# A change to a kernel

A Trainium2 kernel in raw Bass. Each change is traced through the code before it is run; then its result is given, and at the end why.

## The inputs

From the reference program:

~~~python
kernel_name = 'mk_decoder_preln_d2_seqx_r4_bd7a96'
~~~

The reference program's inputs, by name, type and shape:

~~~text
x: float32 [16, 256, 256]
ctx_1024: float32 [16, 77, 256]
mask_Bx1xSxS2_ff0: float32 [16, 1, 256, 77]
mask_SxS2_ik0: int32 [256, 77]
L0_attn_Wq: float32 [256, 256]
L0_attn_Wk: float32 [256, 256]
L0_attn_Wv: float32 [256, 256]
L0_attn_Wo: float32 [256, 256]
L0_attn_bo: float32 [256]
L0_xattn_wq: float32 [256, 16, 16]
L0_xattn_wk: float32 [256, 16, 16]
L0_xattn_wv: float32 [256, 16, 16]
L0_xattn_wo: float32 [16, 16, 256]
L0_ffn_gate_w: float32 [16, 256]
L0_ffn_w1: float32 [16, 256, 512]
L0_ffn_w2: float32 [16, 512, 256]
L1_attn_Wq: float32 [512, 256]
L1_attn_Wkv_down: float32 [64, 256]
L1_attn_Wk_up: float32 [512, 64]
L1_attn_Wv_up: float32 [512, 64]
L1_attn_Wo: float32 [256, 512]
L1_xattn_Wq: float32 [256, 256]
L1_xattn_bq: float32 [256]
L1_xattn_Wk: float32 [256, 256]
L1_xattn_bk: float32 [256]
L1_xattn_Wv: float32 [256, 256]
L1_xattn_bv: float32 [256]
L1_xattn_Wo: float32 [256, 256]
L1_xattn_bo: float32 [256]
L1_ffn_w_gate: float32 [768, 256]
L1_ffn_w_up: float32 [768, 256]
L1_ffn_w_down: float32 [256, 768]
~~~

## The kernel

This version passes the check below. Parts that the changes do not touch are left out, as marked.

~~~python
import numpy as np
import concourse.bass as bass
from concourse import mybir
from collections import namedtuple
from contextlib import ExitStack
F32 = mybir.dt.float32
BF16 = mybir.dt.bfloat16
I32 = mybir.dt.int32
U32 = mybir.dt.uint32
I16 = mybir.dt.int16
U16 = mybir.dt.uint16
ALU = mybir.AluOpType
ACT = mybir.ActivationFunctionType
AX = mybir.AxisListType
RMAX = bass.bass_isa.ReduceOp.max
B, S, D = 16, 256, 256
S2 = 77
H, HD = 16, 16
T = 512
NT = T // 128
NB = T // S
NG = B * S // T
# ... lines 23 to 29 left out
FC = FF1 // 128
BLK = 32
LN_EPS = 1e-5
DEN_EPS = 1e-5
QMAX = 32767.0
WMAX = 7.0
def signals(nc, ctx, names):
    return namedtuple("Signals", names)(*[ctx.enter_context(nc.semaphore(name)) for name in names.split()])
def clear(nc, q):
    numbers = sorted(s.num for s in q)
    while numbers:
        run = 1
        while run < len(numbers) and numbers[run] == numbers[0] + run:
            run += 1
        nc.gpsimd.sem_clear(range(numbers[0], numbers[0] + run))
        numbers = numbers[run:]
    nc.all_engine_barrier()
# ... lines 47 to 52 left out
        sb = lambda name, shape: ctx.enter_context(nc.sbuf_tensor(f"{tag}_{name}", shape, F32))
# ... lines 54 to 59 left out
    def vector(self, v, q, src, n, tiles=range(NT), before=None):
        self.moments(v, q, src, n, tiles, before)
        self.scale(v, q, src, n, tiles)
    def moments(self, v, q, src, n, tiles=range(NT), before=None):
        before = NT * n if before is None else before
# ... lines 65 to 72 left out
    def scale(self, v, q, src, n, tiles=range(NT)):
# ... lines 74 to 77 left out
    def gpsimd(self, g, q, n, tiles=range(NT)):
# ... lines 79 to 81 left out
    def tensor(self, p, q, n, banks, ident, before=None):
        before = NT * n if before is None else before
# ... lines 84 to 96 left out
    for base, mult, pattern, op in conditions:
# ... lines 98 to 103 left out
def layer0(nc, ctx, c, io, dr):
    st = ExitStack()
    with st:
        def sb(name, shape, dt=F32):
            return st.enter_context(nc.sbuf_tensor("a_" + name, shape, dt))
        P = c.banks
        ident = c.ident[:, :]
# ... lines 111 to 122 left out
        before = sb("before", [128, 128], BF16)
# ... lines 124 to 127 left out
        xin = sb("xin", [128, NT, D])
# ... lines 129 to 151 left out
        at = c.wgT[:, :, :].rearrange("p c n -> p (c n)")[:, 0:NT * D].rearrange("p (j n) -> p j n", j=NT)
# ... lines 153 to 168 left out
        top = sb("top", [128, NT, 8])
# ... lines 170 to 194 left out
        x_rows = io["x"].rearrange("(i j p) n -> i p j n", p=128, j=NT)
# ... lines 196 to 250 left out
        NDVE, NROUTER, NPOOL = 7, 20, 23
        with nc.Block() as block:
# ... lines 253 to 390 left out
            def _(p):
# ... lines 392 to 394 left out
                def scores(i, w):
# ... lines 396 to 401 left out
                    for e in range(2):
                        for k in range(2):
                            cols = slice(S * b + 128 * k, S * b + 128 * k + 128)
# ... lines 405 to 824 left out
            def _(v):
# ... lines 826 to 894 left out
                def router_steps(i, done):
                    steps = [NROUTER * i + done]
                    def step(ins):
                        ins.then_inc(q.router, 1)
                        steps[0] += 1
                        v.wait_ge(q.router, steps[0])
                    return step
                def choose(i):
# ... lines 903 to 913 left out
                    step = router_steps(i, 0)
# ... lines 915 to 921 left out
                def count_ranks(i):
                    step = router_steps(i, 3)
# ... lines 924 to 931 left out
                def weigh(i):
                    step = router_steps(i, 7)
# ... lines 934 to 1025 left out
def share(nc, ctx, c):
    room = ctx.enter_context(nc.sbuf_tensor("shared", [128, 10240], F32))
    c.expert_w = [room[:, 2048 * k:2048 * k + 2048] for k in range(3)]
    c.expert_x = room[:, 6144:10240]
    c.arrived = signals(nc, ctx, "ew0 ew1 ew2 ex0 ex1 ex2 first0 first1 first2 first3 first4")
    c.first = (c.arrived.first0, c.arrived.first1, c.arrived.first2, c.arrived.first3, c.arrived.first4)
    def part(at, shape, dt=F32):
        n = int(np.prod(shape))
        v = c.expert_x[:, at:at + n]
        v = v if dt == F32 else v.bitcast(dt)
        return v.rearrange("p (a b) -> p a b", a=shape[0])
# ... lines 1037 to 1046 left out
    pre["slot"] = [ctx.enter_context(nc.sbuf_tensor(f"slot_{k}", [128, TOPK * NT], I32)) for k in range(2)]
    pre["wt"] = [ctx.enter_context(nc.sbuf_tensor(f"wt_{k}", [128, TOPK * NT], F32)) for k in range(2)]
    for n in ("bq", "bk", "bv"):
        pre[n] = ctx.enter_context(nc.sbuf_tensor("second_" + n, [128, 2], F32))
    c.second = pre
    c.second_signals = signals(nc, ctx, "c_w slot0_in slot1_in x0_in x1_in c_ctx_in")
def load_expert(s, c, io, e):
    k = e % 3
    done = (c.arrived.ew0, c.arrived.ew1, c.arrived.ew2)[k]
# ... lines 1056 to 1068 left out
def load_second_projections(s, c, io):
    pre, done = c.second, c.second_signals.c_w
    s.dma_start(pre["wqn"], io["L1_attn_Wq"].rearrange("(m p) n -> p m n", p=128)).then_inc(done, 16)
    s.dma_start(pre["won"], io["L1_attn_Wo"].rearrange("(m p) n -> p m n", p=128)).then_inc(done, 16)
def load_second_weights(s, c, io):
    pre, done = c.second, c.second_signals.c_w
# ... lines 1075 to 1085 left out
def fetch_second(s, c, dr, i):
    pre, sq, k = c.second, c.second_signals, i % 2
# ... lines 1088 to 1091 left out
def fetch_second_context(s, c, io, i):
    cols = io["ctxT"].rearrange("(i b) (c p) k -> i p c b k", b=NB, p=128)
    for u in range(2):
        s.dma_start(c.second["ctxT"][:, u, :, :], cols[i][:, u]).then_inc(c.second_signals.c_ctx_in, 16)
def experts(nc, ctx, c, io, dr):
    st = ExitStack()
    with st:
        def sb(name, shape, dt=F32):
            return st.enter_context(nc.sbuf_tensor("b_" + name, shape, dt))
        P = c.banks
        ident = c.ident[:, :]
        RT = CAP // 128
# ... lines 1104 to 1107 left out
        X = [slots_of(c, k) for k in range(3)]
# ... lines 1109 to 1111 left out
        W = [sb(f"w_rows_{k}", [128, FF1 * D // 128 // BLK, BLK]) for k in range(3)]
# ... lines 1113 to 1116 left out
        out_rows = dr["slots_out"].rearrange("(e j p) d -> e p j d", p=128, j=RT)
# ... lines 1118 to 1124 left out
            def _(s):
                for k, (name, r) in enumerate((("L1_ffn_w_up", FC), ("L1_ffn_w_gate", FC), ("L1_ffn_w_down", D // 128))):
                    s.dma_start(W[k][:, :, :].rearrange("p a b -> p (a b)").rearrange("p (r n) -> p r n", r=r),
                                io[name].rearrange("(r p) n -> p r n", p=128)).then_inc(q.w_in, 16)
                for e in range(E):
                    if e + 3 < E:
                        s.wait_ge(q.xT_psum, RT * (e + 1))
                        load_slots(s, c, dr, e + 3)
                    if e < E - 1:
                        s.wait_ge(q.y_ready, RT * (e + 1))
                        s.dma_start(out_rows[e], Y[e % 2][:, :, :]).then_inc(left[e % 2], 16)
                    if e + 3 < E:
                        load_expert(s, c, io, e + 3)
                    if e == E - 3:
                        load_second_projections(s, c, io)
                    if e == E - 2:
                        s.wait_ge(q.xT_psum, RT * E)
                        fetch_second(s, c, dr, 0)
                        load_second_weights(s, c, io)
                        fetch_second(s, c, dr, 1)
                        fetch_second_context(s, c, io, 0)
                for j in range(RT):
                    s.wait_ge(q.y_ready, RT * (E - 1) + j + 1)
                    s.dma_start(out_rows[E - 1][:, j, :], Y[(E - 1) % 2][:, j, :]).then_inc(left[(E - 1) % 2], 16)
                s.wait_ge(left[0], 16 * (E // 2))
                s.wait_ge(left[1], 16 * (E // 2 - 1 + RT))
# ... lines 1151 to 1212 left out
            def _(a):
                for e in range(E):
                    for n in range(HN):
                        m, f = n // 4, n % 4
                        a.wait_ge(q.g_psum, HN * e + n + 1)
                        a.activation(G[e % 2][:, f, HC * m:HC * m + HC], P[2 + n % 2][:, 0:HC], ACT.Gelu).then_inc(q.g_ready, 1)
                    if 1 <= e <= 3:
                        for m in range(NTURN):
                            a.wait_ge(q.wt_psum, NTURN * (e - 1) + m + 1)
                            a.activation(WT[e - 1][:, 512 * m:512 * m + 512], P[7][:, :], ACT.Copy).then_inc(q.wt_ready, 1)
# ... lines 1223 to 1267 left out
def layer1(nc, ctx, c, io, dr):
    st = ExitStack()
    with st:
        def sb(name, shape, dt=F32):
            return st.enter_context(nc.sbuf_tensor("c_" + name, shape, dt))
        P = c.banks
        ident = c.ident[:, :]
# ... lines 1275 to 1289 left out
        slot, wt, xin = pre["slot"], pre["wt"], pre["xin"]
# ... lines 1291 to 1301 left out
        hT = sb("hT", [128, 2, T])
# ... lines 1303 to 1321 left out
        amax = sb("amax", [128, 1])
# ... lines 1323 to 1327 left out
        sq = c.second_signals
# ... lines 1329 to 1358 left out
        after = {name: n for units in UNITS.values() for name, _, n in units}
        def bank(name, i):
            return P[5 + place[name, i][0]]
        def room(e, name, i):
# ... lines 1363 to 1376 left out
        with nc.Block() as block:
            @block.sync
            def _(s):
                for g in range(-2, NG + 3):
                    if there(g - 2):
                        wait_kept(s, "xout0", g - 2)
                        wait_kept(s, "xout1", g - 2)
                        s.dma_start(x5_rows[g - 2], x5[:, :, :]).then_inc(q.stored, 16)
                    if g >= 1 and there(g):
                        wait_full(s, "xv", g - 1)
                        fetch_second_context(s, c, io, g)
                    if there(g + 4):
                        s.wait_ge(q.mixed, 2 * NT * (g + 3))
                        fetch_second(s, c, dr, g + 4)
                s.wait_ge(q.stored, 16 * NG)
# ... lines 1392 to 1617 left out
            def _(a):
                a.wait_ge(q.absorb_psum, 2)
                for u in range(2):
                    for e in range(2):
                        a.activation(wa[:, u, :, e, :], P[2 * u + e][:, 0:NP * LR].rearrange("p (m r) -> p m r", m=NP), ACT.Copy,
                                     scale=HD1 ** -0.5).then_inc(q.absorb_kept, 1)
# ... lines 1624 to 1707 left out
            def _(v):
# ... lines 1709 to 1728 left out
                def mix(i, k):
# ... lines 1730 to 1732 left out
                    for j in range(NT):
                        if k:
                            v.wait_ge(q.mixed, 2 * NT * i + j + 1)
                        v.scalar_tensor_tensor(x3[i % 3][:, j, :], rows[i % 2][:, k, j, :], wt[i % 2][:, NT * k + j:NT * k + j + 1],
                                               x3[i % 3][:, j, :] if k else xin[i % 2][:, j, :], ALU.mult, ALU.add).then_inc(q.mixed, 1)
                def moments(n, i, x):
# ... lines 1739 to 1746 left out
                    v.tensor_scalar(ve[n][:, :], mv[n][:, :, 1], LN_EPS, None, ALU.add).then_inc(var_s[n], 1)
                def shifts(n, i):
                    v.wait_ge(rstd_s[n], i + 1)
                    v.scalar_tensor_tensor(shift[n][:, :], mv[n][:, :, 0], -1.0, rstd[n][:, :], ALU.mult, ALU.mult).then_inc(shift_s[n], 1)
                def normalise(n, i, x):
# ... lines 1752 to 1754 left out
                    for j in range(NT):
                        v.tensor_scalar(h[n][:, j, :], x[:, j, :], mv[n][:, j, 0:1], rstd[n][:, j:j + 1],
                                        ALU.subtract, ALU.mult).then_inc(h_s[n], 1)
                def add_heads(i, b):
# ... lines 1759 to 1761 left out
                    v.tensor_tensor(x4[i % 2][:, own, :], bank(name, i)[:, :].rearrange("p (j n) -> p j n", j=2), x3[i % 3][:, own, :],
                                    ALU.add).then_inc(freed(name, i), 1)
                def penalties(i):
# ... lines 1765 to 1768 left out
                    for b in range(NB):
                        x = v.tensor_tensor(pen2[:, b, :, :], bcast(row[:, b, :], 1, NB), keep[:, :, :], ALU.mult)
# ... lines 1771 to 1776 left out
                    v.tensor_tensor(pen2[:, :, :, :], pen2[:, :, :, :], bcast(pen[:, :, :], 1, NB), ALU.add).then_inc(q.kept_dve, 1)
                def masked(i):
                    wait_full(v, "xs", i)
                    v.tensor_tensor(L[:, :, :].rearrange("p (b r) k -> p b r k", b=NB),
                                    bank("xs", i)[:, 0:NT * S2].rearrange("p (b r k) -> p b r k", b=NB, r=2),
                                    bcast(keep[:, :, :], 1, NB), ALU.mult).then_inc(freed("xs", i), 1)
                    wait_kept(v, "xs", i)
                    v.wait_ge(q.kept_dve, 2 * i + 2)
                    v.tensor_tensor(L[:, :, :], L[:, :, :], pen2[:, :, :, :].rearrange("p b r k -> p (b r) k"), ALU.add).then_inc(q.L_ready, 1)
                    v.wait_ge(q.L_ready, i + 1)
                    v.tensor_reduce(xmax[:, :], L[:, :, :], AX.X, ALU.max, negate=True).then_inc(q.xmax_ready, 1)
                def add_context(i):
                    v.wait_ge(q.xe_ready, NT * (i + 1))
                    v.reciprocal(xr[:, :], xsum[:, :]).then_inc(q.xr_ready, 1)
# ... lines 1791 to 1794 left out
                    for b in range(NB):
                        name = f"xout{b}"
                        wait_full(v, name, i)
                        for j in range(2):
                            x = v.scalar_tensor_tensor(x5[:, 2 * b + j, :], bank(name, i)[:, D * j:D * j + D], xr[:, 2 * b + j:2 * b + j + 1],
                                                       x4[i % 2][:, 2 * b + j, :], ALU.mult, ALU.add)
                            x.then_inc(freed(name, i), 1)
                def largest(i):
                    v.wait_ge(h_s[2], NT * (i + 1))
                    v.tensor_reduce(amax[:, :], h[2][:, :, :].rearrange("p j n -> p (j n)"), AX.X, ALU.max, apply_absolute_value=True).then_inc(q.amax_part, 1)
                    v.wait_ge(q.amax_part, i + 1)
                    v.tensor_tensor(c.amax[:, :], c.amax[:, :], amax[:, :], ALU.max).then_inc(q.amax_ready, 1)
                for t in range(FIRST, LAST):
# ... lines 1808 to 1826 left out
                    if s == 5 and behind:
                        wait_full(v, "vo", g - 1)
                        v.tensor_tensor(vo[:, :, :], bank("vo", g - 1)[0:S2, :].rearrange("p (b n) -> p b n", b=NB), bcast(bo[0:S2, :], 1, NB),
                                        ALU.add).then_inc(freed("vo", g - 1), 1)
                    if s == 7 and behind:
                        masked(g - 1)
                    if 0 <= t - 1 < NG * NS:
# ... lines 1834 to 1841 left out
                        moments(2, g - 2, x5)
                    if s == 3 and behind:
                        wait_kept(v, "project0", g - 1)
                        wait_kept(v, "project1", g - 1)
                        moments(1, g - 1, x4[(g - 1) % 2])
                    if s == 4 and late:
                        largest(g - 2)
                    if s == 5 and early:
                        mix(g + 2, 0)
                    if s == 6 and early:
                        mix(g + 2, 1)
                    if s == 7 and early:
                        v.wait_ge(q.mixed, 2 * NT * (g + 3))
                        moments(0, g + 2, x3[(g + 2) % 3])
        clear(nc, q)
        clear(nc, sq)
def feed_forward(nc, ctx, c, io, dr, out):
    st = ExitStack()
    with st:
# ... lines 1861 to 2132 stand in the diff
    ctx = ExitStack()
    with ctx:
        c = Common()
        c.banks = [ctx.enter_context(nc.psum_tensor(f"bank{k}", [128, 512], F32)) for k in range(8)]
        c.scattered = ctx.enter_context(nc.semaphore("scattered"))
        c.gathered = ctx.enter_context(nc.semaphore("gathered"))
        c.ident = ctx.enter_context(nc.sbuf_tensor("ident", [128, 128], F32))
        with ExitStack() as once:
            q = signals(nc, once, "ident_made")
            with nc.Block() as block:
                @block.gpsimd
                def _(g):
                    g.memset(c.ident[:, :], 0.0).then_inc(q.ident_made, 1)
                    g.wait_ge(q.ident_made, 1)
                    g.affine_select(out=c.ident[:, :], in_=c.ident[:, :], pattern=[[-1, 128]], base=0, channel_multiplier=1,
                                    compare_op=ALU.not_equal, fill=1.0).then_inc(q.ident_made, 1)
            clear(nc, q)
        c.wuT = ctx.enter_context(nc.sbuf_tensor("wuT", [128, 2, FF1], F32))
        c.wgT = ctx.enter_context(nc.sbuf_tensor("wgT", [128, 2, FF1], F32))
        c.wdT = ctx.enter_context(nc.sbuf_tensor("wdT", [128, FC, D], F32))
        c.hT_all = ctx.enter_context(nc.sbuf_tensor("hT_all", [128, 2, B * S], F32))
        c.amax = ctx.enter_context(nc.sbuf_tensor("amax_all", [128, 1], F32))
        with ExitStack() as layers:
            share(nc, layers, c)
            layer0(nc, ctx, c, io, dr)
            experts(nc, ctx, c, io, dr)
            layer1(nc, ctx, c, io, dr)
        feed_forward(nc, ctx, c, io, dr, out)
def kernel(**inputs):
# ... lines 2162 to 2167 left out
    lay["x"] = t["x"].reshape(B * S, D)
    lay["ctxT"] = t["ctx_1024"].transpose(0, 2, 1)
    lay["mask_Bx1xSxS2_ff0"] = t["mask_Bx1xSxS2_ff0"].reshape(B * S, S2)
    del lay["ctx_1024"]
    for k in ("L0_attn_Wq", "L0_attn_Wk", "L0_attn_Wv", "L0_attn_Wo", "L0_ffn_gate_w",
              "L1_attn_Wkv_down", "L1_attn_Wo", "L1_xattn_Wq"):
        lay[k] = t[k].T
# ... lines 2175 to 2179 left out
    for k, v in lay.items():
        arrays[k] = _np.ascontiguousarray(v)
        io[k] = nc.dram_tensor(k, v.shape, _mybir.dt.from_np(v.dtype), kind="ExternalInput").ap()
    f32, i32 = _mybir.dt.float32, _mybir.dt.int32
    dr = {}
    for k, shape, dt in (("x_a", (B * S, D), f32), ("x_c", (B * S, D), f32), ("slots_in", (SLOTS, D), f32),
                         ("slots_out", (SLOTS, D), f32), ("slot_g", (NG, 128, TOPK * NT), i32),
                         ("wt", (NG, 128, TOPK * NT), f32)):
        dr[k] = nc.dram_tensor("t_" + k, shape, dt, kind="Internal").ap()
    out = nc.dram_tensor("out", (B * S, D), f32, kind="ExternalOutput").ap()
    program(nc, io, dr, out)
    r = _run(nc, [arrays], core_ids=[0])
    return r.results[0]["out"].reshape(B, S, D)
~~~

## The check

Each version is built for the chip and then run in the instruction-level simulator with its race detector on. The run must end, and the outputs must be finite and agree with the reference within bounds. A version can fail by a data race, a semaphore race, a deadlock, NaN or inf, wrong values, a read of memory that it has not written, or a refusal by the build. The simulator fills memory that was never written with NaN and refuses most reads of bytes that still belong to an earlier tile.

## Change 1, to the kernel above

~~~diff
--- before.py
+++ after.py
@@ -1861,272 +1861,288 @@
         def sb(name, shape, dt=F32):
             return st.enter_context(nc.sbuf_tensor("d_" + name, shape, dt))
         P = c.banks
-        ident = c.ident[:, :]
         NTOK = B * S
-        wuT, wgT, wdT = c.wuT, c.wgT, c.wdT
+        NU = NG * FC
+        NTILE = NU // 2
+        W = 2 * T
+        wuT, wgT, wdT, hT = c.wuT, c.wgT, c.wdT, c.hT_all
         raw = sb("raw", [128, FC, NTOK])
-        mx = sb("mx", [128, 1])
-        amx = sb("amx", [128, 1])
-        pcur = sb("pcur", [128, 8])
-        gmx = [sb(f"gmx_{n}", [128, 1]) for n in range(2)]
-        cur = sb("cur", [128, 4 * FC])
-        cur1 = sb("cur1", [128, 1])
-        scale = {k: sb("scale_" + k, [128, 1]) for k in "xugao"}
-        inv = {k: sb("inv_" + k, [128, 1]) for k in "xugao"}
+        NOWN = 13
+        up = sb("up", [128, NOWN * W])
+        cur = {k: sb("cur_" + k, [128, n]) for k, n in (("g", NU), ("u", NU), ("a", NTILE), ("o", NTILE))}
+        top = {k: sb("top_" + k, [128, 1]) for k in "guao"}
+        top["x"] = c.amax
+        gmx = {k: sb("gmx_" + k, [128, 1]) for k in "xguao"}
+        scale = {k: sb("scale_" + k, [128, 1]) for k in "xguao"}
+        inv = {k: sb("inv_" + k, [128, 1]) for k in "xguao"}
         unit = {k: sb("unit_" + k, [128, 1]) for k in "ao"}
-        def make_scales(*kinds, zeroed=(mx,)):
-            with ExitStack() as once:
-                q = signals(nc, once, "all_max scale_steps")
-                with nc.Block() as block:
-                    @block.gpsimd
-                    def _(g):
-                        for n, (k, src, unit, factors) in enumerate(kinds):
-                            g.partition_all_reduce(gmx[n][:, :], src[:, :], 128, RMAX).then_inc(q.all_max, 1)
-                    @block.vector
-                    def _(v):
-                        steps = [0]
-                        def step(ins):
-                            ins.then_inc(q.scale_steps, 1)
-                            steps[0] += 1
-                            v.wait_ge(q.scale_steps, steps[0])
-                        for n, (k, src, unit, factors) in enumerate(kinds):
-                            if unit is not None:
-                                step(v.tensor_scalar(unit[:, :], factors[0], factors[1], None, ALU.mult))
-                            v.wait_ge(q.all_max, n + 1)
-                            if unit is not None:
-                                step(v.tensor_scalar(gmx[n][:, :], gmx[n][:, :], unit[:, :], None, ALU.mult))
-                            step(v.tensor_scalar(scale[k][:, :], gmx[n][:, :], 1.0 / QMAX, 1e-12, ALU.mult, ALU.max))
-                            step(v.reciprocal(inv[k][:, :], scale[k][:, :]))
-                            if unit is not None:
-                                step(v.tensor_scalar(inv[k][:, :], inv[k][:, :], unit[:, :], None, ALU.mult))
-                        for m in zeroed:
-                            v.memset(m[:, :], 0.0)
-                clear(nc, q)
-        def quantise_input():
-            with ExitStack() as once:
-                q = signals(nc, once, "xi_ready xq_ready")
-                xi = raw[:, 0:1, :].bitcast(I16)
-                with nc.Block() as block:
-                    @block.scalar
-                    def _(a):
-                        part = xi[:, 0, 0:NTOK]
-                        a.activation(part, c.hT_all[:, 0, :], ACT.Copy, scale=inv["x"][:, :]).then_inc(q.xi_ready, 1)
-                        a.wait_ge(q.xi_ready, 1)
-                        a.activation(c.hT_all[:, 0, :], part, ACT.Copy, scale=scale["x"][:, :])
-                    @block.vector
-                    def _(v):
-                        part = xi[:, 0, NTOK:2 * NTOK]
-                        v.tensor_scalar(part, c.hT_all[:, 1, :], inv["x"][:, :], None, ALU.mult).then_inc(q.xq_ready, 1)
-                        v.wait_ge(q.xq_ready, 1)
-                        v.tensor_scalar(c.hT_all[:, 1, :], part, scale["x"][:, :], None, ALU.mult)
-                clear(nc, q)
-        TP = T // 2
-        NPC = 8
-        def carve(tiles, width):
-            room = c.hT_all[:, :, :].rearrange("p c t -> p (c t)")
-            at, out = 0, {}
-            for k, dt in tiles:
-                words = FC * width // (1 if dt == F32 else 2)
-                part = room[:, at:at + words]
-                out[k] = (part if dt == F32 else part.bitcast(dt)).rearrange("p (f t) -> p f t", f=FC)
-                at += words
-            assert at <= 2 * B * S
-            return out
-        K = 4
-        def bank_magnitude(v, n, ready, done):
-            v.wait_ge(ready, n + 1)
-            v.tensor_reduce(cur[:, n:n + 1], P[n % 8][:, :], AX.X, ALU.max, apply_absolute_value=True).then_inc(done, 1)
-        def running(v, src, count, part, into, total, done):
-            v.wait_ge(part, count)
-            v.tensor_reduce(cur1[:, :], src[:, 0:count], AX.X, ALU.max).then_inc(total, 1)
-            v.wait_ge(total, 1)
-            v.tensor_tensor(into[:, :], into[:, :], cur1[:, :], ALU.max).then_inc(done, 1)
-        def products(p, i, wT, cur_ready, r_psum):
-            for n in range(K * FC):
-                k, f = n // FC, n % FC
-                if n >= 8:
-                    p.wait_ge(cur_ready, n - 7)
-                for u in range(2):
-                    t = p.matmul(P[n % 8][:, :], wT[:, u, 128 * f:128 * f + 128], c.hT_all[:, u, bass.ts(K * i + k, T)],
-                                 start=(u == 0), stop=(u == 1))
-                t.then_inc(r_psum, 1)
-        def keep_product(a, i, n, r_psum, raw_ready):
-            a.wait_ge(r_psum, n + 1)
-            a.activation(raw[:, n % FC, bass.ts(K * i + n // FC, T)], P[n % 8][:, :], ACT.Copy).then_inc(raw_ready, 1)
-        make_scales(("x", c.amax, None, None))
-        quantise_input()
-        with ExitStack() as once:
-            q = signals(nc, once, "g_psum_d graw_ready gcur_ready gcur_total gcur_done")
-            with nc.Fori(0, NG // K) as i:
-                with nc.Block() as block:
-                    @block.vector
-                    def _(v):
-                        for n in range(K * FC):
-                            bank_magnitude(v, n, q.graw_ready, q.gcur_ready)
-                        running(v, cur, K * FC, q.gcur_ready, mx, q.gcur_total, q.gcur_done)
-                    @block.tensor
-                    def _(p):
-                        products(p, i, wgT, q.gcur_ready, q.g_psum_d)
-                    @block.scalar
-                    def _(a):
-                        for n in range(K * FC):
-                            keep_product(a, i, n, q.g_psum_d, q.graw_ready)
-                clear(nc, q)
-        make_scales(("g", mx, None, None), zeroed=(mx, amx))
-        gi = sb("gate_int", [128, FC, NTOK], I16)
-        with ExitStack() as once:
-            q = signals(nc, once, "u_psum_d uraw_ready ucur_ready ucur_total ucur_done gi_ready sig_ready sq_ready sq1_ready act_ready act_part act_total act_done")
-            sig = (wgT[:, :, :].rearrange("p c n -> p (c n)").rearrange("p (f t) -> p f t", f=FC),
-                   once.enter_context(nc.sbuf_tensor("sig_1", [128, FC, TP], F32)))
-            sq = [once.enter_context(nc.sbuf_tensor(f"sig_int_{k}", [128, FC, TP], U16)) for k in range(2)]
-            with nc.Fori(0, NG // K) as i:
-                with nc.Block() as block:
-                    @block.vector
-                    def _(v):
-                        def activate(n, done, between):
-                            part = sig[n % 2][:, :, :]
-                            v.wait_ge(done, n // 2 + 1)
-                            v.tensor_tensor(part, sq[n % 2][:, :, :], gi[:, :, bass.ts(NPC * i + n, TP)], ALU.mult).then_inc(q.act_ready, 1)
-                            between()
-                            v.wait_ge(q.act_ready, n + 1)
-                            v.tensor_reduce(pcur[:, n:n + 1], part, AX.XY, ALU.max, apply_absolute_value=True).then_inc(q.act_part, 1)
-                        def banks(k, fs):
-                            for f in fs:
-                                bank_magnitude(v, FC * k + f, q.uraw_ready, q.ucur_ready)
-                        for k in range(K):
-                            v.wait_ge(q.sig_ready, 2 * k + 1)
-                            if k:
-                                v.wait_ge(q.act_ready, 2 * k - 1)
-                            v.tensor_scalar(sq[0][:, :, :], sig[0][:, :, :], 65536.0, None, ALU.mult).then_inc(q.sq_ready, 1)
-                            if k:
-                                banks(k - 1, (4, ))
-                            activate(2 * k, q.sq_ready, (lambda: banks(k - 1, (5, ))) if k else (lambda: None))
-                            activate(2 * k + 1, q.sq1_ready, lambda: banks(k, (0, )))
-                            banks(k, (1, 2, 3))
-                        banks(K - 1, (4, 5))
-                        running(v, cur, K * FC, q.ucur_ready, mx, q.ucur_total, q.ucur_done)
-                        v.wait_ge(q.ucur_done, 1)
-                        v.wait_ge(q.act_part, NPC)
-                        v.tensor_reduce(cur1[:, :], pcur[:, 0:NPC], AX.X, ALU.max).then_inc(q.act_total, 1)
-                        v.wait_ge(q.act_total, 1)
-                        v.tensor_tensor(amx[:, :], amx[:, :], cur1[:, :], ALU.max).then_inc(q.act_done, 1)
-                    @block.tensor
-                    def _(p):
-                        products(p, i, wuT, q.ucur_ready, q.u_psum_d)
-                    @block.scalar
-                    def _(a):
-                        for k in range(K):
-                            for n in (2 * k, 2 * k + 1):
-                                part = gi[:, :, bass.ts(NPC * i + n, TP)]
-                                a.activation(part, raw[:, :, bass.ts(NPC * i + n, TP)], ACT.Copy, scale=inv["g"][:, :]).then_inc(q.gi_ready, 1)
-                                if n >= 2:
-                                    a.wait_ge(q.act_part, n - 1)
-                                a.wait_ge(q.gi_ready, n + 1)
-                                a.activation(sig[n % 2][:, :, :], part, ACT.Sigmoid, scale=scale["g"][:, :]).then_inc(q.sig_ready, 1)
-                            if k:
-                                a.wait_ge(q.act_ready, 2 * k)
-                            a.wait_ge(q.sig_ready, 2 * k + 2)
-                            a.activation(sq[1][:, :, :], sig[1][:, :, :], ACT.Copy, scale=65536.0).then_inc(q.sq1_ready, 1)
-                            for n in range(FC * k, FC * k + FC):
-                                keep_product(a, i, n, q.u_psum_d, q.uraw_ready)
-                clear(nc, q)
-        make_scales(("u", mx, None, None), ("a", amx, unit["a"], (scale["g"][:, :], 1.0 / 65536.0)))
-        with ExitStack() as once:
-            q = signals(nc, once, "sg_ready sr_ready ui_ready ai_ready prod_ready p_part p_total p_done")
-            tl = carve([(n + str(k), dt) for k in range(2) for n, dt in (("sig", F32), ("sq", U16), ("ui", I16), ("ai", I16))], TP)
-            with nc.Fori(0, NTOK // (TP * NPC)) as i:
-                with nc.Block() as block:
-                    @block.vector
-                    def _(v):
-                        def magnitude(n):
-                            v.wait_ge(q.prod_ready, n + 1)
-                            v.tensor_reduce(pcur[:, n:n + 1], raw[:, :, bass.ts(NPC * i + n, TP)], AX.XY, ALU.max,
-                                            apply_absolute_value=True).then_inc(q.p_part, 1)
-                        for n in range(NPC):
-                            k = n % 2
-                            v.wait_ge(q.sr_ready, n + 1)
-                            if n >= 2:
-                                v.wait_ge(q.prod_ready, n - 1)
-                            v.scalar_tensor_tensor(tl[f"ai{k}"], tl[f"sq{k}"], inv["a"][:, :], gi[:, :, bass.ts(NPC * i + n, TP)],
-                                                   ALU.mult, ALU.mult).then_inc(q.ai_ready, 1)
-                            if n:
-                                magnitude(n - 1)
-                            v.wait_ge(q.ui_ready, n + 1)
-                            v.wait_ge(q.ai_ready, n + 1)
-                            v.tensor_tensor(raw[:, :, bass.ts(NPC * i + n, TP)], tl[f"ai{k}"], tl[f"ui{k}"], ALU.mult).then_inc(q.prod_ready, 1)
-                        magnitude(NPC - 1)
-                        running(v, pcur, NPC, q.p_part, mx, q.p_total, q.p_done)
-                    @block.scalar
-                    def _(a):
-                        for n in range(NPC):
-                            k = n % 2
-                            if n >= 2:
-                                a.wait_ge(q.sr_ready, n - 1)
-                            a.activation(tl[f"sig{k}"], gi[:, :, bass.ts(NPC * i + n, TP)], ACT.Sigmoid, scale=scale["g"][:, :]).then_inc(q.sg_ready, 1)
-                            if n >= 2:
-                                a.wait_ge(q.prod_ready, n - 1)
-                            a.activation(tl[f"ui{k}"], raw[:, :, bass.ts(NPC * i + n, TP)], ACT.Copy, scale=inv["u"][:, :]).then_inc(q.ui_ready, 1)
-                            a.wait_ge(q.sg_ready, n + 1)
-                            a.activation(tl[f"sq{k}"], tl[f"sig{k}"], ACT.Copy, scale=65536.0).then_inc(q.sr_ready, 1)
-                clear(nc, q)
-        make_scales(("o", mx, unit["o"], (scale["a"][:, :], scale["u"][:, :])))
-        with ExitStack() as once:
-            q = signals(nc, once, "xf_in0 xf_in1 xf_in2 xf_in3 oi_ready of_ready y_psum y_ready y_out")
-            pieces = [(0, 0), (0, 1)] + [(k, None) for k in range(1, K)]
-            arrived = (q.xf_in0, q.xf_in1, q.xf_in2, q.xf_in3)
-            tl = carve((("of0", F32), ("of1", F32), ("oi", I16)), T)
-            room = gi[:, :, :].rearrange("p f t -> p (f t)").bitcast(F32)
-            xin = [room[:, NT * D * k:NT * D * k + NT * D].rearrange("p (j n) -> p j n", j=NT) for k in range(K)]
-            with nc.Fori(0, NG // K) as i:
-                with nc.Block() as block:
-                    @block.sync
-                    def _(s):
-                        for k in range(K):
-                            s.dma_start(xin[k], dr["x_c"].rearrange("(i j p) n -> i p j n", p=128, j=NT)[K * i + k]).then_inc(arrived[k], 16)
-                        for k in range(K):
-                            s.wait_ge(q.y_ready, NT * (k + 1))
-                            s.dma_start(out.rearrange("(i j p) n -> i p j n", p=128, j=NT)[K * i + k], xin[k]).then_inc(q.y_out, 16)
-                        s.wait_ge(q.y_out, 16 * K)
-                    def part(tile, half):
-                        return tile if half is None else tile[:, :, TP * half:TP * half + TP]
-                    @block.scalar
-                    def _(a):
-                        for n, (k, half) in enumerate(pieces):
-                            if n >= 2:
-                                a.wait_ge(q.of_ready, n)
-                            r = raw[:, :, bass.ts(K * i + k, T)] if half is None else raw[:, :, bass.ts(NPC * i + half, TP)]
-                            a.activation(part(tl["oi"], half), r, ACT.Copy, scale=inv["o"][:, :]).then_inc(q.oi_ready, 1)
-                    @block.vector
-                    def _(v):
-                        def scale_back(n):
-                            k, half = pieces[n]
-                            v.wait_ge(q.oi_ready, n + 1)
-                            if k >= 2:
-                                v.wait_ge(q.y_psum, NT * (k - 1))
-                            v.tensor_scalar(part(tl[f"of{k % 2}"], half), part(tl["oi"], half), scale["o"][:, :], None, ALU.mult).then_inc(q.of_ready, 1)
-                        for n in range(3):
-                            scale_back(n)
-                        for k in range(K):
-                            v.wait_ge(arrived[k], 16)
-                            for j in range(NT):
-                                n = NT * k + j
-                                v.wait_ge(q.y_psum, n + 1)
-                                v.tensor_tensor(xin[k][:, j, :], P[n % 8][:, 0:D], xin[k][:, j, :], ALU.add).then_inc(q.y_ready, 1)
-                            if k + 2 < K:
-                                scale_back(k + 3)
-                    @block.tensor
-                    def _(p):
-                        for k in range(K):
-                            for j in range(NT):
-                                n = NT * k + j
-                                p.wait_ge(q.of_ready, k + 2 if k else 1 + j // 2)
-                                if n >= 8:
-                                    p.wait_ge(q.y_ready, n - 7)
-                                for f in range(FC):
-                                    t = p.matmul(P[n % 8][:, 0:D], tl[f"of{k % 2}"][:, f, 128 * j:128 * j + 128], wdT[:, f, :],
-                                                 start=(f == 0), stop=(f == FC - 1))
-                                t.then_inc(q.y_psum, 1)
-                clear(nc, q)
+        spare = wgT[:, :, :].rearrange("p c n -> p (c n)")
+        sig = spare[:, 0:W]
+        sq = [spare[:, W:W + T].bitcast(U16), sb("sig_int", [128, W], U16)[:, :]]
+        gi = [sb(f"gate_int_{k}", [128, W], I16)[:, :] for k in range(3)]
+        NI = 3
+        a_room = gi
+        u_room = [sig.bitcast(I16)[:, W * k:W * k + W] for k in range(2)] + [sq[1].bitcast(I16)]
+        def pair(ap):
+            return ap.rearrange("p (f t) -> p f t", t=T)
+        IN_BANKS = (19, 20, 22, 23)
+        def unit_bank(m):
+            return P[m % 8] if m < NU - 2 else P[m % 8 - 4]
+        def up_tile(n):
+            if n < NOWN:
+                return pair(up[:, W * n:W * n + W])
+            i = n - NOWN if n < 19 else NG - 2
+            return hT[:, :, T * i:T * i + T]
+        def tile(n):
+            f = n % (FC // 2)
+            g = n // (FC // 2)
+            return raw[:, 2 * f:2 * f + 2, T * g:T * g + T]
+        def kept_until(m):
+            return NU + sum(k // 2 not in IN_BANKS for k in range(m + 1))
+        def sig_by_scalar(n):
+            return n % 3 == 2
+        def by_scalar_until(n):
+            return sum(sig_by_scalar(m) for m in range(n + 1))
+        def wait_sig_int(e, n):
+            if sig_by_scalar(n):
+                e.wait_ge(q.sq_ready_s, by_scalar_until(n))
+            else:
+                e.wait_ge(q.sq_ready_v, n + 1 - by_scalar_until(n))
+        of = [pair(up[:, NG * NT * D:NG * NT * D + FC * T]), pair(hT[:, 0, 0:FC * T])]
+        oi = [pair(hT[:, 1, FC * T // 2 * k:FC * T // 2 * k + FC * T // 2].bitcast(I16)) for k in range(2)]
+        xin = [up[:, NT * D * g:NT * D * g + NT * D].rearrange("p (j n) -> p j n", j=NT) for g in range(NG)]
+        PIECES = [(0, 0, T // 2), (0, T // 2, T // 2)] + [(g, 0, T) for g in range(1, NG)]
+        x_rows = dr["x_c"].rearrange("(i j p) n -> i p j n", p=128, j=NT)
+        out_rows = out.rearrange("(i j p) n -> i p j n", p=128, j=NT)
+        q = signals(nc, st, "all_max max_made scale_steps scaled xi_ready xq_ready unit_made unit_kept bank_free "
+                            "gi_ready sig_ready sq_ready_s sq_ready_v act_ready act_part ui_ready ai_first ai_ready prod_ready prod_part "
+                            "oi_ready of_ready y_psum y_ready y_out "
+                            + " ".join(f"xf_in{g}" for g in range(NG)))
+        arrived = (q.xf_in0, q.xf_in1, q.xf_in2, q.xf_in3, q.xf_in4, q.xf_in5, q.xf_in6, q.xf_in7)
+        with nc.Block() as block:
+            @block.sync
+            def _(s):
+                s.wait_ge(q.ui_ready, NG * NT * D // W)
+                for g in range(NG):
+                    s.dma_start(xin[g], x_rows[g]).then_inc(arrived[g], 16)
+                for g in range(NG - 1):
+                    s.wait_ge(q.y_ready, NT * (g + 1))
+                    s.dma_start(out_rows[g], xin[g]).then_inc(q.y_out, 16)
+                for j in range(NT):
+                    s.wait_ge(q.y_ready, NT * (NG - 1) + j + 1)
+                    s.dma_start(out_rows[NG - 1][:, j, :], xin[NG - 1][:, j, :]).then_inc(q.y_out, 16)
+                s.wait_ge(q.y_out, 16 * (NG - 1 + NT))
+            @block.gpsimd
+            def _(p):
+                def all_max(k, n):
+                    if n:
+                        p.wait_ge(q.max_made, n)
+                    p.partition_all_reduce(gmx[k][:, :], top[k][:, :], 128, RMAX).then_inc(q.all_max, 1)
+                all_max("x", 0)
+                all_max("g", 1)
+                all_max("u", 2)
+                all_max("a", 3)
+                all_max("o", 4)
+            @block.tensor
+            def _(p):
+                def product(wT, m, bank):
+                    g, f = m // FC, m % FC
+                    for u in range(2):
+                        t = p.matmul(bank[:, :], wT[:, u, 128 * f:128 * f + 128], hT[:, u, T * g:T * g + T], start=(u == 0), stop=(u == 1))
+                    t.then_inc(q.unit_made, 1)
+                for m in range(NU):
+                    if m % FC == 0:
+                        p.wait_ge(q.xq_ready, m // FC + 1)
+                    if m >= 8:
+                        p.wait_ge(q.bank_free, m - 7)
+                    product(wgT, m, P[m % 8])
+                for m in range(NU):
+                    p.wait_ge(q.bank_free, NU + m - (7 if m < NU - 2 else 3))
+                    product(wuT, m, unit_bank(m))
+                for g in range(NG):
+                    for j in range(NT):
+                        n = NT * g + j
+                        p.wait_ge(q.of_ready, g + 2 if g else 1 + j // 2)
+                        if n >= 8:
+                            p.wait_ge(q.y_ready, n - 7)
+                        else:
+                            p.wait_ge(q.bank_free, 2 * NU)
+                        for f in range(FC):
+                            t = p.matmul(P[n % 8][:, 0:D], of[g % 2][:, f, 128 * j:128 * j + 128], wdT[:, f, :], start=(f == 0), stop=(f == FC - 1))
+                        t.then_inc(q.y_psum, 1)
+            @block.scalar
+            def _(a):
+                def keep_up(m):
+                    n = m // 2
+                    if n not in IN_BANKS:
+                        a.wait_ge(q.unit_made, NU + m + 1)
+                        a.activation(up_tile(n)[:, m % 2, :], unit_bank(m)[:, :], ACT.Copy).then_inc(q.unit_kept, 1)
+                def gate_int(n):
+                    if n >= 3:
+                        a.wait_ge(q.act_ready, n - 2)
+                    a.activation(pair(gi[n % 3]), tile(n), ACT.Copy, scale=inv["g"][:, :]).then_inc(q.gi_ready, 1)
+                def sigmoid(n):
+                    if n:
+                        wait_sig_int(a, n - 1)
+                    a.wait_ge(q.gi_ready, n + 1)
+                    a.activation(sig, gi[n % 3], ACT.Sigmoid, scale=scale["g"][:, :]).then_inc(q.sig_ready, 1)
+                def sigmoid_int(n):
+                    a.wait_ge(q.sig_ready, n + 1)
+                    a.wait_ge(q.act_ready, n - 1)
+                    a.activation(sq[n % 2], sig, ACT.Copy, scale=65536.0).then_inc(q.sq_ready_s, 1)
+                for m in range(NU):
+                    a.wait_ge(q.unit_made, m + 1)
+                    a.activation(raw[:, m % FC, T * (m // FC):T * (m // FC) + T], P[m % 8][:, :], ACT.Copy).then_inc(q.unit_kept, 1)
+                for m in range(4):
+                    keep_up(m)
+                a.wait_ge(q.scaled, 2)
+                gate_int(0)
+                gate_int(1)
+                sigmoid(0)
+                for n in range(1, NTILE):
+                    if n + 1 < NTILE:
+                        keep_up(2 * n + 2)
+                    sigmoid(n)
+                    if n + 1 < NTILE:
+                        gate_int(n + 1)
+                    if sig_by_scalar(n):
+                        sigmoid_int(n)
+                    if n + 1 < NTILE:
+                        keep_up(2 * n + 3)
+                a.wait_ge(q.scaled, 3)
+                for n in range(NTILE):
+                    if n >= NI:
+                        a.wait_ge(q.prod_ready, n - NI + 1)
+                    if n in IN_BANKS:
+                        for m in (2 * n, 2 * n + 1):
+                            x = a.activation(u_room[n % NI][:, T * (m % 2):T * (m % 2) + T], unit_bank(m)[:, :], ACT.Copy, scale=inv["u"][:, :])
+                    else:
+                        x = a.activation(pair(u_room[n % NI]), up_tile(n), ACT.Copy, scale=inv["u"][:, :])
+                    x.then_inc(q.ui_ready, 1)
+                    if n:
+                        if n == 1:
+                            a.wait_ge(q.scaled, 4)
+                        a.activation(pair(a_room[n % NI]), tile(n), ACT.Copy, scale=inv["a"][:, :]).then_inc(q.ai_ready, 1)
+                a.wait_ge(q.scaled, 5)
+                for n, (g, at, width) in enumerate(PIECES):
+                    if n >= 3:
+                        a.wait_ge(q.of_ready, n - 1)
+                    a.activation(oi[g % 2][:, :, at:at + width], raw[:, :, T * g + at:T * g + at + width], ACT.Copy, scale=inv["o"][:, :]).then_inc(q.oi_ready, 1)
+            @block.vector
+            def _(v):
+                steps = [0]
+                def step(ins):
+                    ins.then_inc(q.scale_steps, 1)
+                    steps[0] += 1
+                    v.wait_ge(q.scale_steps, steps[0])
+                def make_scale(k, n, factors=None):
+                    if factors is not None:
+                        step(v.tensor_scalar(unit[k][:, :], factors[0], factors[1], None, ALU.mult))
+                    v.wait_ge(q.all_max, n + 1)
+                    if factors is not None:
+                        step(v.tensor_scalar(gmx[k][:, :], gmx[k][:, :], unit[k][:, :], None, ALU.mult))
+                    step(v.tensor_scalar(scale[k][:, :], gmx[k][:, :], 1.0 / QMAX, 1e-12, ALU.mult, ALU.max))
+                    if factors is None:
+                        v.reciprocal(inv[k][:, :], scale[k][:, :]).then_inc(q.scaled, 1)
+                    else:
+                        step(v.reciprocal(inv[k][:, :], scale[k][:, :]))
+                        v.tensor_scalar(inv[k][:, :], inv[k][:, :], unit[k][:, :], None, ALU.mult).then_inc(q.scaled, 1)
+                    v.wait_ge(q.scaled, n + 1)
+                def largest(k):
+                    v.tensor_reduce(top[k][:, :], cur[k][:, :], AX.X, ALU.max).then_inc(q.max_made, 1)
+                def quantise_input(g):
+                    cols = hT[:, :, T * g:T * g + T]
+                    xi = pair(gi[g % 2])
+                    v.tensor_scalar(xi, cols, inv["x"][:, :], None, ALU.mult).then_inc(q.xi_ready, 1)
+                    v.wait_ge(q.xi_ready, g + 1)
+                    v.tensor_scalar(cols, xi, scale["x"][:, :], None, ALU.mult).then_inc(q.xq_ready, 1)
+                def gate_magnitude(m):
+                    v.wait_ge(q.unit_kept, m + 1)
+                    v.tensor_reduce(cur["g"][:, m:m + 1], P[m % 8][:, :], AX.X, ALU.max, apply_absolute_value=True).then_inc(q.bank_free, 1)
+                def up_magnitude(m):
+                    if m // 2 in IN_BANKS:
+                        v.wait_ge(q.unit_made, NU + m + 1)
+                    else:
+                        v.wait_ge(q.unit_kept, kept_until(m))
+                    v.tensor_reduce(cur["u"][:, m:m + 1], unit_bank(m)[:, :], AX.X, ALU.max, apply_absolute_value=True).then_inc(q.bank_free, 1)
+                def sigmoid_int(n):
+                    v.wait_ge(q.sig_ready, n + 1)
+                    if n >= 2:
+                        v.wait_ge(q.act_ready, n - 1)
+                    v.tensor_scalar(sq[n % 2], sig, 65536.0, None, ALU.mult).then_inc(q.sq_ready_v, 1)
+                def activate(n):
+                    v.wait_ge(q.gi_ready, n + 1)
+                    wait_sig_int(v, n)
+                    v.tensor_tensor(tile(n), pair(sq[n % 2]), pair(gi[n % 3]), ALU.mult).then_inc(q.act_ready, 1)
+                def act_magnitude(n):
+                    v.wait_ge(q.act_ready, n + 1)
+                    v.tensor_reduce(cur["a"][:, n:n + 1], tile(n), AX.XY, ALU.max, apply_absolute_value=True).then_inc(q.act_part, 1)
+                def product(n):
+                    v.wait_ge(q.ui_ready, n + 1)
+                    if n:
+                        v.wait_ge(q.ai_ready, n)
+                    else:
+                        v.wait_ge(q.ai_first, 1)
+                    v.tensor_tensor(tile(n), pair(a_room[n % NI]), pair(u_room[n % NI]), ALU.mult).then_inc(q.prod_ready, 1)
+                def product_magnitude(n):
+                    v.wait_ge(q.prod_ready, n + 1)
+                    v.tensor_reduce(cur["o"][:, n:n + 1], tile(n), AX.XY, ALU.max, apply_absolute_value=True).then_inc(q.prod_part, 1)
+                make_scale("x", 0)
+                quantise_input(0)
+                quantise_input(1)
+                for m in range(NU):
+                    gate_magnitude(m)
+                    if m % FC == 1 and m // FC + 2 < NG:
+                        quantise_input(m // FC + 2)
+                v.wait_ge(q.bank_free, NU)
+                largest("g")
+                make_scale("g", 1)
+                for m in range(4):
+                    up_magnitude(m)
+                sigmoid_int(0)
+                for n in range(NTILE):
+                    if n + 1 < NTILE and not sig_by_scalar(n + 1):
+                        sigmoid_int(n + 1)
+                    activate(n)
+                    if n + 2 < NTILE:
+                        up_magnitude(2 * n + 4)
+                    if n + 1 < NTILE:
+                        act_magnitude(n)
+                    if n + 2 < NTILE:
+                        up_magnitude(2 * n + 5)
+                v.wait_ge(q.bank_free, 2 * NU)
+                largest("u")
+                act_magnitude(NTILE - 1)
+                v.wait_ge(q.act_part, NTILE)
+                largest("a")
+                make_scale("u", 2)
+                make_scale("a", 3, (scale["g"][:, :], 1.0 / 65536.0))
+                v.tensor_scalar(pair(a_room[0]), tile(0), inv["a"][:, :], None, ALU.mult).then_inc(q.ai_first, 1)
+                for n in range(NTILE):
+                    product(n)
+                    if n:
+                        product_magnitude(n - 1)
+                product_magnitude(NTILE - 1)
+                v.wait_ge(q.prod_part, NTILE)
+                largest("o")
+                make_scale("o", 4, (scale["a"][:, :], scale["u"][:, :]))
+                def scale_back(n):
+                    g, at, width = PIECES[n]
+                    v.wait_ge(q.oi_ready, n + 1)
+                    if g >= 2:
+                        v.wait_ge(q.y_psum, NT * (g - 1))
+                    v.tensor_scalar(of[g % 2][:, :, at:at + width], oi[g % 2][:, :, at:at + width], scale["o"][:, :], None, ALU.mult).then_inc(q.of_ready, 1)
+                for n in range(3):
+                    scale_back(n)
+                for g in range(NG):
+                    v.wait_ge(arrived[g], 16)
+                    for j in range(NT):
+                        n = NT * g + j
+                        v.wait_ge(q.y_psum, n + 1)
+                        v.tensor_tensor(xin[g][:, j, :], P[n % 8][:, 0:D], xin[g][:, j, :], ALU.add).then_inc(q.y_ready, 1)
+                    if g + 2 < NG:
+                        scale_back(g + 3)
+        clear(nc, q)
 class Common:
     pass
 def program(nc, io, dr, out):
~~~

### Trace

**Step 1. The diff, in order.**
- Setup: the `ident` alias, `mx`, `amx`, `pcur`, `cur1`, the full-length `gi`, `sig_1` and two `sig_int` go. New are `up` [128,13312], `sig_int`, three `gate_int`, `cur`/`top`/`gmx` dicts.
- Aliases: `sig`, `sq[0]` in wgT; `u_room` in sig and `sq[1]`; `a_room` is `gi`; `of`, `oi`, `xin` in `up` and hT.
- Bank maps: `IN_BANKS`, `unit_bank`, `up_tile`.
- Signals: one set of 33, one block, one `clear`.
- Sync, gpsimd, tensor, scalar and vector streams replace the loops.

**Step 2. Sizes.** The old lists `(4, )`, `(5, )`, `(0, )`, `(1, 2, 3)` cover FC = 6. So FF1 = 768, NU = 48, NTILE = 24, W = 1024, NG = 8.
- Bytes per partition: raw 98304, up 53248, three weights 18432, hT_all 32768, ident 512, sig_int 2048, gi 6144, cur 576. That is 212032, and 22 one-word tensors add 88: 212120.
- The Trainium skill's SBUF page gives about 208 KiB usable, 212992. With each one-word tensor padded to 32 bytes the sum is 212736, still inside.
- The big tensors before were 98304+49152+6144+6144 = 159744; now 98304+53248+2048+6144 = 159744. Growth is 464 bytes of small ones. Unseen builder constants cannot be added; the printed sum fits.

**Step 3. Aliases in bounds.** `spare` has 1536 words: sig takes 0..1023, `sq[0]` 1024..1535. `of[0]` is up words 8192..11263 of 13312. `of[1]` is hT half 0, words 0..3071; `oi` is half 1, words 0..1535 and 1536..3071. All inside.

**Step 4. Quantising the input.** Is gi[g%2] rewritten while still being read? `quantise_input(2)` follows `gate_magnitude(1)`, which waits `unit_kept` 2. ACT got that from PE, which waited `xq_ready` 1. For g = 7 the call follows m = 31, whose unit is in group 5, and PE waited `xq_ready` 6, so g = 5 is finished. `xi_ready` orders the in-place write of `cols`. PE group g waits `xq_ready` g+1.

**Step 5. Gate units and banks.** PE m = 8 waits `bank_free` 1, from magnitude 0, which waited `unit_kept` 1; so both readers of bank 0 are done. The last, m = 47, waits 40. Up unit 0 waits 41, which is gate unit 40, bank 0. ACT and DVE never read one bank together, because `gate_magnitude` waits on ACT's copy.

**Step 6. Up units kept in PSUM.** Tiles 19, 20, 22, 23 are units 38,39 (banks 6,7), 40,41 (0,1), 44,45 (4,5), 46,47 (6-4=2, 7-4=3). Units 42,43 use banks 2,3. Does 46 overwrite a live bank? It waits `bank_free` NU+43, which is magnitude 42 done, and that waited ACT's copy through `kept_until(42)`. Unit 47 waits for magnitude 43. Unit 44 waits NU+37, freeing bank 4 of unit 36. Eight distinct banks stay held.

**Step 7. Up tiles written over hT.** Tile 13 (units 26,27) goes to group 0; tile 18 (36,37) to group 5; tile 21 (42,43) to group 6. `keep_up(36)` waits `unit_made` NU+37, and units 30..35 read group 5. The TensorE page says matmuls complete in program order, so they are done. Units 36..41 read group 6, all before 42.

**Step 8. Sigmoid pipeline, data.**
- `gate_int(n)` waits `act_ready` n-2, which is activate(n-3), the last reader of gi[n%3]; ACT's own sigmoid(n-3) precedes that through the sig-int chain.
- `sigmoid(n)` waits the integer form of n-1, so sig is free. Counts: n = 2 needs `sq_ready_s` 1; n = 3 needs `sq_ready_v` 4-1 = 3 (0, 1, 3).
- Both `sigmoid_int` forms wait `act_ready` n-1, which is activate(n-2) on the same `sq[n % 2]`.
- Writing sig over wgT: ACT has waited `unit_made` 48, so the gate matmuls are done.
- `activate(n)` overwrites tile(n) after `gi_ready` n+1, the last read of the raw gate.

**Step 9. Sigmoid pipeline, deadlock.** DVE trip n asks `sig_ready` n+2 before activate(n), when n+1 is not a scalar turn.
- ACT then needs keep_up(2n+4), for which PE needs magnitude 2n-4; DVE has done through 2n+3.
- gate_int(n+1) needs activate(n-2), done. Trip n = 2: sig int 3 waits sigmoid(3), which waits ACT's own sig int 2, which waits activate(0). Done.
- up_magnitude(2n+5) needs ACT trip n+1's tail: gate_int(n+2) wants activate(n-1). Done.
- Last: 23%3 = 2, so ACT converts it, wanting activate(21); DVE at activate(23) has passed that. No cycle.

**Step 10. Scales.** `max_made` goes g, u, a, o = 1..4, matching `all_max` arguments; waits on `all_max` are 1..5. `bank_free` 48 and 96, `act_part` 24 and `prod_part` 24 cover each `cur`: up columns 0..3 plus 4..47, act 0..22 plus 23. The arithmetic of `inv["a"]` and `inv["o"]` keeps the old unit factors. The activation is now rounded to fp32 once before quantising, a tiny difference.

**Step 11. Product phase.** u_room[0] and [1] cover sig, last read by ACT's sig int 23. ACT waits `scaled` 3, which follows act_magnitude(23) and so activate(23), so sig and `sq[1]` are free. gi likewise. product(n) waits `ai_ready` n (tiles 1..n) or `ai_first`. Reuse at n = 3 waits `prod_ready` 1. For banked tiles only the second activation increments; the PSUM page gives ScalarE strict FIFO, so the first is covered. No DVE magnitude remains on those banks after `scaled` 3.

**Step 12. Output.**
- Sync waits `ui_ready` 8: up tiles 0..7, exactly xin's 8192 words, have been read.
- ACT piece n = 3 (g = 2) waits `of_ready` 2: pieces 0 and 1 of `oi[0]`. n = 8 waits 7, which includes piece 6, group 5, the earlier `oi[1]`.
- `scale_back` for g = 2 waits `y_psum` 4, freeing `of[0]`. PE g = 1 waits `of_ready` 3; g = 0 waits 1,1,2,2.
- Could PE overwrite a bank ACT still reads as up? `of_ready` comes after `scaled` 5, after every product, after every `ui_ready`.
- `y_out` ends at 16·11, each DMA counted; intermediate values are not waited on. The inputs have one semaphore each.

**Step 13. Operands and semaphores.** The add into xin has one PSUM input. GpSimd touches SBUF only. Each new compute semaphore is incremented by one engine. Names are held in `st` until the final `clear`. Whether every earlier number was cleared lies partly in lines left out; `layer1` prints its clears.

**Step 14. Weighing.** No fault found. The riskiest access is unit 46/47 in banks 2/3, closed by `(7 if m < NU - 2 else 3)` with `kept_until`; next is the SBUF margin, which the sum leaves positive. The forecast is a pass.

Verdict before the run: it passes the check (chance of passing: 88 in 100).

### Result

The version passed the check.

## Why change 1 passed

A near version failed with a semaphore race:

~~~text
SemaphoreRace: DVE (I-17758) waits for semaphore $251 ai_ready >= 1, which can be met by DVE (I-17755) (incremented it to 1) and also by Activation (I-17253) (incremented it to 2), Activation (I-17255) (incremented it to 3): on hardware the wait may pass after either.
~~~

From that version to this one:

~~~diff
--- before.py
+++ after.py
@@ -1916,5 +1916,5 @@
         out_rows = out.rearrange("(i j p) n -> i p j n", p=128, j=NT)
         q = signals(nc, st, "all_max max_made scale_steps scaled xi_ready xq_ready unit_made unit_kept bank_free "
-                            "gi_ready sig_ready sq_ready_s sq_ready_v act_ready act_part ui_ready ai_ready prod_ready prod_part "
+                            "gi_ready sig_ready sq_ready_s sq_ready_v act_ready act_part ui_ready ai_first ai_ready prod_ready prod_part "
                             "oi_ready of_ready y_psum y_ready y_out "
                             + " ".join(f"xf_in{g}" for g in range(NG)))
@@ -2080,5 +2080,8 @@
                 def product(n):
                     v.wait_ge(q.ui_ready, n + 1)
-                    v.wait_ge(q.ai_ready, n + 1)
+                    if n:
+                        v.wait_ge(q.ai_ready, n)
+                    else:
+                        v.wait_ge(q.ai_first, 1)
                     v.tensor_tensor(tile(n), pair(a_room[n % NI]), pair(u_room[n % NI]), ALU.mult).then_inc(q.prod_ready, 1)
                 def product_magnitude(n):
@@ -2115,5 +2118,5 @@
                 make_scale("u", 2)
                 make_scale("a", 3, (scale["g"][:, :], 1.0 / 65536.0))
-                v.tensor_scalar(pair(a_room[0]), tile(0), inv["a"][:, :], None, ALU.mult).then_inc(q.ai_ready, 1)
+                v.tensor_scalar(pair(a_room[0]), tile(0), inv["a"][:, :], None, ALU.mult).then_inc(q.ai_first, 1)
                 for n in range(NTILE):
                     product(n)
~~~

The place where it could most easily have broken is the product phase, where two engines fill `a_room`. DVE writes tile 0 with `v.tensor_scalar(pair(a_room[0]), ...)`; ACT writes tiles 1 to 23 under `if n:`.

In the near version both incremented `ai_ready`. DVE's `product(0)` waited for `ai_ready >= 1`. ACT waits only for `scaled` 4 and the slot waits from n = 3 before its own increments, so nothing orders ACT's increments for tiles 1 and 2 behind DVE's. The message names this: I-17755 on DVE raised it to 1, I-17253 and I-17255 on Activation to 2 and 3, and I-17758's wait may pass after either. By the code, ACT's increment for tile 1 could let `product(0)` read `a_room[0]` before DVE's write had landed.

Here `ai_first` has one increment, from DVE, and only `product(0)` waits on it. `ai_ready` is incremented by ACT alone, so `v.wait_ge(q.ai_ready, n)` means tiles 1 to n are written.

The rule, from the message: a wait must not be open to being met by increments other than those it counts. The Trainium skill supports the hazard: the Vector engine page says same-engine order does not make a read after a write safe.

On a chip. No chip run of this version is shown, and a pass in the simulator leaves that open.

The trace in hindsight. The forecast was right. Step 11 decided it with "product(n) waits `ai_ready` n (tiles 1..n) or `ai_first`", and step 13 with "Each new compute semaphore is incremented by one engine". Step 5's "ACT and DVE never read one bank together" holds for the gate units.

Step 4's "g = 7 the call follows m = 31, whose unit is in group 5" is right: `m % FC == 1` and `m // FC + 2` equal to 7 give m = 31, and 31 // 6 = 5.

Step 2 rested on unseen builder constants and step 13 on clears in lines left out; the pass settles both for the build and the simulator.

To carry over. When a change splits one buffer's filling between two engines, check that each completion semaphore a reader waits on is incremented by one engine only, or that every increment the wait does not count is ordered after the wait or after the increments it counts.
